# A change to a kernel

A Trainium2 kernel in raw Bass. Each change is traced through the code before it is run; then its result is given, and at the end why.

## The inputs

From the reference program:

~~~python
kernel_name = 'mk_conv_seq_d1_conv_nhwc256_r2_4ada1e'
~~~

The reference program's inputs, by name, type and shape:

~~~text
x: float32 [16, 32, 32, 128]
L0_conv_ln_gamma: float32 [128]
L0_conv_ln_beta: float32 [128]
L0_conv_mlp_w1: float32 [32, 4]
L0_conv_mlp_b1: float32 [32]
L0_conv_mlp_w2: float32 [4, 32]
L0_conv_mlp_b2: float32 [4]
L0_conv_in_w: float32 [256, 128]
L0_conv_in_b: float32 [256]
L0_conv_gru_wih_f: float32 [384, 256]
L0_conv_gru_whh_f: float32 [384, 128]
L0_conv_gru_bih_f: float32 [384]
L0_conv_gru_bhh_f: float32 [384]
L0_conv_gru_wih_b: float32 [384, 256]
L0_conv_gru_whh_b: float32 [384, 128]
L0_conv_gru_bih_b: float32 [384]
L0_conv_gru_bhh_b: float32 [384]
L0_conv_out_w: float32 [128, 256]
L0_conv_out_b: float32 [128]
~~~

## The kernel

This version passes the check below.

~~~python
from contextlib import ExitStack
import concourse.bass as bass
from concourse import mybir
P = 128
B, H, WD, C = 16, 32, 32, 128
L = H * WD
DI = 2 * C
HID = 128
TB = 8
NBLK = L // TB
RING = 2 * TB
COLS = 2 * B
TPP = L // P
EDGE = 2 * TB
EARLY = 16
SLOTS = 4
JA = 1
N_PE = 14
BIG = 1.5 * 2.0 ** 12
NORM_MIN = 2.0 ** 5
TOP = 2.0 ** 14
EPS = 1e-5
F32 = mybir.dt.float32
BF16 = mybir.dt.bfloat16
F16 = mybir.dt.float16
I32 = mybir.dt.int32
ALU = mybir.AluOpType
ACT = mybir.ActivationFunctionType
AX = mybir.AxisListType.X
G_R, G_Z, G_N, G_HN = range(4)
C_IDENT = 0
C_LEFT = C_IDENT + P
C_LEFT_EDGE = C_LEFT + P
C_RIGHT = C_LEFT_EDGE + P
C_RIGHT_EDGE = C_RIGHT + P
C_DIFF = C_RIGHT_EDGE + P
C_RESIZE = C_DIFF + P
C_WEIGHTS = C_RESIZE + P
C_POOL = C_WEIGHTS + 3 * TPP
C_IND = C_POOL + 3 * TPP * 4
C_END = C_IND + 2 * P
def shape_constants():
    import numpy as np
    t = np.zeros((P, C_END), np.float32)
    t[:, C_IDENT:C_IDENT + P] = np.eye(P)
    resize = np.zeros((H, H))
    taps = np.zeros((WD, 3))
    edge = np.full(H, 3.0)
    edge[[0, H - 1]] = 2.0
    for i in range(H):
        src = min(max((i + 0.5) * (H + 2) / H - 0.5, 0.0), H + 1)
        lo = int(np.floor(src))
        w = src - lo
        for k, v in ((lo, 1.0 - w), (min(lo + 1, H + 1), w)):
            row = k - 1
            taps[i, row - i + 1] += v
            row = -row if row < 0 else (2 * (H - 1) - row if row > H - 1 else row)
            resize[row, i] += v
    pool_h = resize @ edge
    share = 1.0 / (9.0 * H * WD)
    per_row = P // H
    weights = t[:, C_WEIGHTS:C_WEIGHTS + 3 * TPP].reshape(P, 3, TPP)
    pool = np.zeros((P, 3, TPP, 4))
    for p in range(P):
        h, k = divmod(p, per_row)
        if k > 0:
            t[p - 1, C_LEFT + p] = 1.0
        else:
            t[p, C_LEFT_EDGE + p] = 1.0
        if k < per_row - 1:
            t[p + 1, C_RIGHT + p] = 1.0
        else:
            t[p, C_RIGHT_EDGE + p] = 1.0
        if 0 < h < H - 1:
            t[p + per_row, C_DIFF + p] = 1.0 / C
            t[p - per_row, C_DIFF + p] = -1.0 / C
        for h2 in range(H):
            t[p, C_RESIZE + h2 * per_row + k] = resize[h, h2] / C
        for j in range(TPP):
            w = k * TPP + j
            weights[p, :, j] = taps[w]
            pool[p, 0, j, 0] = pool_h[h] * edge[w] * share / C
            pool[p, 1, j, 1] = edge[h] * pool_h[w] * share
            pool[p, 0:2, j, 2] = 0.5 * pool[p, 0:2, j, 0:2].sum(-1)
            pool[p, 2, j, 3] = edge[h] * edge[w] * share
    t[:, C_WEIGHTS:C_WEIGHTS + 3 * TPP] = weights.reshape(P, 3 * TPP)
    t[:, C_POOL:C_POOL + 3 * TPP * 4] = pool.reshape(P, 3 * TPP * 4)
    ind = t[:, C_IND:C_IND + 2 * P].reshape(P, TB, 2, B)
    for part in range(3):
        for d in range(2):
            ind[3 * d + part, :, d, :] = 1.0
    t[:, C_IND:C_IND + 2 * P] = ind.reshape(P, 2 * P)
    return t
def build(nc, x, gamma, beta, w1t, b1, w2t, b2, in_w, in_b, wiht, whht, bih, bhh, outwt, out_b, consts, out):
    ctx = ExitStack()
    def sb(name, shape, dt=F32):
        return ctx.enter_context(nc.sbuf_tensor(name, shape, dt))
    def sem(name):
        return ctx.enter_context(nc.semaphore(name))
    seq = sb("seq", [P, B, L])
    big = sb("big", [P, L * B])
    seq_v = big[:, :].rearrange("c (b t) -> c b t", b=B)
    tiles = big[:, :].rearrange("p (k c) -> p k c", c=C)
    xin = sb("xin", [P, SLOTS, TPP, C])
    stats = sb("stats", [P, SLOTS, TPP, 6])
    moments = sb("moments", [P, SLOTS, TPP, 2])
    std = sb("std", [P, SLOTS, TPP])
    rstd = sb("rstd", [P, SLOTS, TPP])
    shift = sb("shift", [P, SLOTS, TPP])
    gamma_row = sb("gamma_row", [P, C])
    gray_rows = sb("gray_rows", [B, L])
    pick = sb("pick", [P, 2 * B - 1])
    gray = sb("gray", [P, B, TPP + 2])
    ones = sb("ones", [P, P])
    gb = sb("gb", [P, 2])
    eps = sb("eps", [P, 1])
    table = sb("table", [P, 1])
    con = sb("con", [P, C_END])
    ind = sb("ind", [6, 2 * P], BF16)
    inw = sb("inw", [P, DI // P, C])
    inb = sb("inb", [P, DI // P])
    wih = sb("wih", [P, 2, DI // P, 3 * HID])
    whh = sb("whh", [P, 2, 3 * HID])
    wsplit = sb("wsplit", [P, 3, 2, 3 * HID], F16)
    square = sb("square", [P, 2 * 3 * HID])
    sums = sb("sums", [P, 1])
    norm = sb("norm", [P, 2])
    scale = sb("scale", [P, 2])
    sk = sb("sk", [P, 2])
    usual = sb("usual", [1, 1], I32)
    wcomb = sb("wcomb", [P, 2, 3 * HID])
    outw = sb("outw", [P, 2, C])
    weighted = wih.rearrange("p d k m -> p (d k m)")[:, 0:TPP * C].rearrange("p (j c) -> p j c", c=C)
    bfold = sb("bfold", [P, 2, 3])
    bih_col = sb("bih_col", [P, 2, 3])
    bhh_col = sb("bhh_col", [P, 2, 3])
    bias_col = sb("bias_col", [P, 9])
    bias_bf = sb("bias_bf", [P, 3, 9], BF16)
    bias_part = sb("bias_part", [P, 9 * 3])
    bias6 = sb("bias6", [6, 4 * HID], BF16)
    obias = sb("obias", [3, C], BF16)
    ones3 = sb("ones3", [3, P], BF16)
    mlp1 = sb("mlp1", [4, 32])
    mlpb1 = sb("mlpb1", [32, 1])
    mlp2 = sb("mlp2", [32, 4])
    mlpb2 = sb("mlpb2", [P, 4])
    room = xin[:, 0].rearrange("p j c -> p (j c)")
    vert = room[:, 0:B * (TPP + 2)].rearrange("p (b j) -> p b j", b=B)
    wide = xin[:, 1].rearrange("p j c -> p (j c)").rearrange("p (k b j) -> p k b j", k=8, b=B)
    horiz, across = wide[:, 0], wide[:, 1]
    taps = wide[:, 2:5]
    turned_gap = wide[:, 5]
    scores = sb("scores", [4, B])
    hid1 = sb("hid1", [32, B])
    terms = sb("terms", [32, 4, B])
    lg = sb("lg", [P, 4, B])
    peak = sb("peak", [P, B])
    total_p = sb("total_p", [P, B])
    below = sb("below", [P, 3, B])
    mask = sb("mask", [P, B], I32)
    state = sb("state", [P, 2, RING + 1, 3 * B])
    drive = sb("drive", [P, 2, 3 * COLS])
    halves = sb("halves", [P, 2, 2, 2, B], F16)
    rpair = sb("rpair", [P, 2, 2 * COLS])
    gain = sb("gain", [P, 2, 3 * COLS])
    pair = [ctx.enter_context(nc.psum_tensor(f"bank{i}", [P, 1024], F32)) for i in range(4)]
    bank = [pair[i // 2][:, 512 * (i % 2):512 * (i % 2 + 1)] for i in range(8)]
    R, Z = bank[0:2], bank[2:4]
    NX = (bank[4:6], bank[6:8])
    Y = [R[q][:, 2 * P:4 * P] for q in range(2)]
    def candidate_of(q, e, d):
        return NX[q][d][:, 2 * P + 2 * B * e:2 * P + 2 * B * (e + 1)]
    w_in = sem("w_in")
    proj_in = sem("proj_in")
    whh_in = sem("whh_in")
    first_in = sem("first_in")
    x_in = [sem(f"x_in{q}") for q in range(SLOTS)]
    stats_set = sem("stats_set")
    moments_set = sem("moments_set")
    std_set = sem("std_set")
    rstd_set = sem("rstd_set")
    shift_set = sem("shift_set")
    xhat_act = sem("xhat_act")
    xhat_pool = sem("xhat_pool")
    raw_gray = sem("raw_gray")
    gray_sum = sem("gray_sum")
    gray_copied = sem("gray_copied")
    gray_turned = sem("gray_turned")
    select_rest = sem("select_rest")
    fold_set = sem("fold_set")
    link_g = sem("link_g")
    xT_set = sem("xT_set")
    seq_set = sem("seq_set")
    w_mm = sem("w_mm")
    link_v = sem("link_v")
    bias_split = sem("bias_split")
    bias_mm = sem("bias_mm")
    bias_rows = sem("bias_rows")
    cast_set = sem("cast_set")
    eps_set = sem("eps_set")
    gray_mm = sem("gray_mm")
    gray_set = sem("gray_set")
    halo_mm = sem("halo_mm")
    halo_set = sem("halo_set")
    diff_mm = sem("diff_mm")
    horiz_set = sem("horiz_set")
    vert_set = sem("vert_set")
    resize_mm = sem("resize_mm")
    gap_set = sem("gap_set")
    terms_set = sem("terms_set")
    high_set = sem("high_set")
    weights_set = sem("weights_set")
    scores_mm = sem("scores_mm")
    scores_set = sem("scores_set")
    hid_mm = sem("hid_mm")
    hid_set = sem("hid_set")
    logits_mm = sem("logits_mm")
    logits_set = sem("logits_set")
    exp_set = sem("exp_set")
    select_done = sem("select_done")
    init_done = sem("init_done")
    reset_pre = [sem(f"reset_pre{d}") for d in range(2)]
    update_pre = [sem(f"update_pre{d}") for d in range(2)]
    reset_and_hn = [sem(f"reset_and_hn{d}") for d in range(2)]
    update_ready = [sem(f"update_ready{d}") for d in range(2)]
    cand_pre = [sem(f"cand_pre{d}") for d in range(2)]
    state_ready = [sem(f"state_ready{d}") for d in range(2)]
    halves_ready = [sem(f"halves_ready{d}") for d in range(2)]
    drive_ready = [sem(f"drive_ready{d}") for d in range(2)]
    square_set = sem("square_set")
    norm_mm = sem("norm_mm")
    norm_set = sem("norm_set")
    scale_set = sem("scale_set")
    y_ready = sem("y_ready")
    y_used = sem("y_used")
    tile_in0 = sem("tile_in0")
    tile_in1 = sem("tile_in1")
    out_done = sem("out_done")
    tile_in = (tile_in0, tile_in1)
    x_tok = x.rearrange("b h w c -> b (h w) c")
    out_tok = out.rearrange("b h w c -> b (h w) c")
    x_part = x_tok.rearrange("b (p j) c -> b p (j c)", j=TPP)
    N_PARAM = 10
    N_PROJ = 4
    N_REC = 2
    N_FIRST = 4
    def xhat_slot(n):
        return n % SLOTS if n < B - 1 else (n + 1) % SLOTS
    def place(s, d):
        return s if d == 0 else TB - 1 - s
    def state_of(r, d):
        return state[:, d, r // TB * TB + place(r % TB, d), :].rearrange("p (n k) -> p n k", k=3)
    def thirds_of(t, e, d):
        return t[:, e, 3 * B * d:3 * B * (d + 1)].rearrange("p (n k) -> p n k", k=3)
    def tile_of(k):
        early = k if k < EARLY else k - (NBLK - 2 * EARLY)
        return xin[:, early // TPP, early % TPP, :] if min(k, NBLK - 1 - k) < EARLY else tiles[:, k, :]
    block = ctx.enter_context(nc.Block())
    @block.sync
    def _(sp):
        def load_image(n):
            if n >= SLOTS:
                sp.wait_ge(xT_set, n + (1 - SLOTS))
            sp.dma_start(xin[:, n % SLOTS].rearrange("p j c -> p (j c)"), x_part[n]).then_inc(x_in[n % SLOTS], 16)
        load_image(0)
        load_image(1)
        for dst, src in ((con[:, 0:P], consts[:, 0:P]), (gb[:, 0:1], gamma), (gb[:, 1:2], beta),
                         (gamma_row[:, :], gamma.rearrange("c a -> a c").to_broadcast((P, C)))):
            sp.dma_start(dst, src).then_inc(first_in, 16)
        for dst, src in ((inw[:, :, :], in_w.rearrange("(k p) c -> p k c", p=P)), (inb[:, :], in_b),
                         (wih[:, 0], wiht[0].rearrange("(k p) m -> p k m", p=P)),
                         (wih[:, 1], wiht[1].rearrange("(k p) m -> p k m", p=P))):
            sp.dma_start(dst, src).then_inc(proj_in, 16)
        load_image(2)
        load_image(3)
        for d in range(2):
            sp.dma_start(whh[:, d], whht[d]).then_inc(whh_in, 16)
        params = (
            (mlp1[:, :], w1t), (mlpb1[:, :], b1), (mlp2[:, :], w2t),
            (mlpb2[:, :], b2.to_broadcast((P, 4))),
            (bih_col[:, :, :], bih), (bhh_col[:, :, :], bhh), (bias_col[:, 8:9], out_b),
            (outw[:, 0], outwt[0:HID]), (outw[:, 1], outwt[HID:2 * HID]),
            (con[:, P:C_END], consts[:, P:C_END]),
        )
        assert len(params) == N_PARAM
        for n in range(SLOTS, B):
            load_image(n)
            if n >= SLOTS + 2:
                for dst, src in params[(n - SLOTS) - 2:(n - SLOTS) - 1]:
                    sp.dma_start(dst, src).then_inc(w_in, 16)
        sp.wait_ge(select_done, 1)
        def tile_rows(t, k):
            return t[:, k * TB:(k + 1) * TB, :].rearrange("b s c -> s b c")
        def load_tiles(k, q, wait):
            if wait is not None:
                sp.wait_ge(y_used, wait)
            for kk in (k, k * -1 + (NBLK - 1)):
                sp.dma_start(tile_of(kk), tile_rows(x_tok, kk)).then_inc(tile_in[q], 16)
        load_tiles(0, 0, None)
        load_tiles(1, 1, None)
        for i in range(1, NBLK // 4):
            for q in range(2):
                if i * 2 + q == EARLY:
                    sp.wait_ge(select_rest, 1)
                load_tiles(i * 2 + q, q, i * 4 + (2 * q - 2))
        for i in range(NBLK // 4, NBLK // 2):
            for q in range(2):
                for d in range(2):
                    k = i * 2 + q
                    kk = k if d == 0 else k * -1 + (NBLK - 1)
                    sp.wait_ge(y_used, i * 4 + (2 * q + d + 1))
                    sp.dma_start(tile_rows(out_tok, kk), tile_of(kk)).then_inc(out_done, 16)
        sp.wait_ge(out_done, 16 * NBLK)
    N_INIT = 15
    @block.gpsimd
    def _(g):
        g.memset(ones[:, :], 1.0).then_inc(init_done, 1)
        g.memset(pick[:, 0:B - 1], 0.0).then_inc(init_done, 1)
        g.memset(pick[:, B - 1:B], 1.0).then_inc(init_done, 1)
        g.memset(pick[:, B:2 * B - 1], 0.0).then_inc(init_done, 1)
        g.memset(rpair[:, :, :], 0.0).then_inc(init_done, 1)
        for e in range(2):
            thirds = gain[:, e, :].rearrange("p (n k) -> p n k", k=3)
            g.memset(thirds[:, :, 0], 0.0).then_inc(init_done, 1)
            g.memset(thirds[:, :, 2], 1.0).then_inc(init_done, 1)
            thirds = drive[:, e, :].rearrange("p (n k) -> p n k", k=3)
            g.memset(thirds[:, :, 1], 0.0).then_inc(init_done, 1)
            g.memset(thirds[:, :, 2], -BIG).then_inc(init_done, 1)
        g.memset(halves[:, :, :, :, :], 0.0).then_inc(init_done, 1)
        g.memset(state[:, :, RING, :], 0.0).then_inc(init_done, 1)
        def normalise(n):
            q, to = n % SLOTS, xhat_slot(n)
            g.wait_ge(shift_set, n + 1)
            if to != q:
                g.wait_ge(xT_set, n + (2 - SLOTS))
            for j in range(JA, TPP):
                ins = g.tensor_scalar(xin[:, to, j, :], xin[:, q, j, :], rstd[:, q, j:j + 1], shift[:, q, j:j + 1],
                                      ALU.mult, ALU.add)
            ins.then_inc(xhat_pool, 1)
        g.wait_ge(first_in, 16 * N_FIRST)
        for n in range(B):
            normalise(n)
        links = [0]
        def link(ins):
            links[0] += 1
            ins.then_inc(link_g, 1)
            g.wait_ge(link_g, links[0])
        g.wait_ge(w_in, 16 * N_PARAM)
        g.wait_ge(fold_set, 1)
        total = bias_col[:, 0:8].rearrange("p (g d) -> p d g", d=2)
        link(g.tensor_tensor(total[:, :, 0:3], bfold[:, :, :], bih_col[:, :, :], ALU.add))
        link(g.tensor_tensor(total[:, :, 0:2], total[:, :, 0:2], bhh_col[:, :, 0:2], ALU.add))
        link(g.tensor_copy(total[:, :, 3], bhh_col[:, :, 2]))
        g.wait_ge(scale_set, 1)
        link(g.tensor_scalar(bias_col[:, 0:8], bias_col[:, 0:8], sk[:, 0:1], None, ALU.mult))
        for k in range(3):
            link(g.tensor_copy(bias_bf[:, k, :], bias_col[:, :]))
            if k < 2:
                link(g.tensor_tensor(bias_col[:, :], bias_col[:, :], bias_bf[:, k, :], ALU.subtract))
        g.tensor_copy(bias_part[:, :].rearrange("p (n k) -> p k n", k=3), bias_bf[:, :, :]).then_inc(bias_split, 1)
        g.tensor_copy(ind[:, :], con[0:6, C_IND:C_IND + 2 * P]).then_inc(cast_set, 1)
    @block.scalar
    def _(act):
        def deviation(n):
            q = n % SLOTS
            act.wait_ge(moments_set, n + 1)
            act.activation(std[:, q, :], moments[:, q, :, 1], ACT.Sqrt, bias=eps[:, 0:1]).then_inc(std_set, 1)
        def normalise(n):
            q, to = n % SLOTS, xhat_slot(n)
            act.wait_ge(shift_set, n + 1)
            if to != q:
                act.wait_ge(xT_set, n + (2 - SLOTS))
            for j in range(JA):
                ins = act.activation(xin[:, to, j, :], xin[:, q, j, :], ACT.Identity,
                                     bias=shift[:, q, j:j + 1], scale=rstd[:, q, j:j + 1])
            ins.then_inc(xhat_act, 1)
        def evacuate_rows(n):
            act.wait_ge(xT_set, n + 1)
            act.activation(seq[:, n, :].rearrange("c (p j) -> c p j", j=TPP),
                           pair[n % 2][:, :].rearrange("c (j p) -> c p j", j=TPP),
                           ACT.Identity, bias=gb[:, 1:2], scale=gb[:, 0:1]).then_inc(seq_set, 1)
        def evacuate_columns(n):
            act.activation(seq_v[:, n, :].rearrange("c (m j h) -> c j m h", m=WD // TPP, j=TPP),
                           pair[n % 2][:, :].rearrange("c (j h m) -> c j m h", j=TPP, m=WD // TPP),
                           ACT.Identity, bias=gb[:, 1:2], scale=gb[:, 0:1]).then_inc(seq_set, 1)
        act.wait_ge(eps_set, 1)
        act.activation(table[:, :], eps[:, :], ACT.Sqrt)
        deviation(0)
        act.wait_ge(first_in, 16 * N_FIRST)
        w_all = whh[:, :, :].rearrange("p d n -> p (d n)")
        parts = [wsplit[:, k].rearrange("p d n -> p (d n)") for k in range(3)]
        for n in range(B):
            normalise(n)
            if n == N_PE + 1:
                act.wait_ge(gray_mm, N_PE)
                act.copy(gray_rows[:, :], pair[2][0:B, :]).then_inc(gray_copied, 1)
            if n > 0:
                evacuate_rows(n - 1)
            if n < B - 1:
                deviation(n + 1)
            if n > 0:
                evacuate_columns(n - 1)
            if n == 4:
                act.wait_ge(whh_in, 16 * N_REC)
                act.activation(square[:, :], w_all, ACT.Square, accum_out=sums[:, 0:1]).then_inc(square_set, 1)
            if n == 5:
                act.wait_ge(w_mm, 1)
                for d in range(2):
                    ins = act.copy(bfold[:, d, :], bank[6 + d][:, 3 * HID:3 * HID + 3])
                ins.then_inc(fold_set, 1)
            if n == 7:
                act.wait_ge(norm_mm, 1)
                act.activation(norm[:, 0:1], bank[6][:, 500:501], ACT.Sqrt).then_inc(norm_set, 1)
            if n == 9:
                act.wait_ge(scale_set, 1)
                act.activation(parts[0], w_all, ACT.Identity, scale=sk[:, 0:1]).then_inc(high_set, 1)
            if n == 10:
                act.activation(parts[2], w_all, ACT.Identity, scale=sk[:, 1:2]).then_inc(weights_set, 1)
            if n in (11, 12):
                d = n - 11
                act.activation(wcomb[:, d, :], bank[6 + d][:, 0:3 * HID], ACT.Identity,
                               scale=sk[:, 0:1]).then_inc(fold_set, 1)
        evacuate_rows(B - 1)
        evacuate_columns(B - 1)
        act.wait_ge(bias_mm, 1)
        act.copy(bias6[:, :], bank[0][0:6, :])
        act.copy(obias[:, :], bank[1][0:3, 0:C]).then_inc(bias_rows, 1)
        act.wait_ge(logits_set, 1)
        act.activation(lg[:, :, :], lg[:, :, :], ACT.Exp).then_inc(exp_set, 1)
        act.activation(table[:, :], eps[:, :], ACT.Sigmoid)
        act.wait_ge(init_done, N_INIT)
        def body(base, inverse, negative):
            for r in range(RING):
                q, s, e = r // TB, r % TB, r % 2
                turn = base + (r + 1)
                for d in range(2):
                    at = place(s, d) * COLS + d * B
                    act.wait_ge(reset_pre[d], turn)
                    act.activation(rpair[:, e, 2 * B * d:2 * B * (d + 1)].rearrange("p (n k) -> p n k", k=2)[:, :, 1],
                                   R[q][:, at:at + B], ACT.Sigmoid, scale=inverse).then_inc(reset_and_hn[d], 1)
                    act.wait_ge(update_pre[d], turn)
                    act.activation(thirds_of(gain, e, d)[:, :, 1],
                                   Z[q][:, at:at + B], ACT.Sigmoid, scale=negative).then_inc(update_ready[d], 1)
                    act.wait_ge(cand_pre[d], turn)
                    act.activation(thirds_of(drive, e, d)[:, :, 0],
                                   candidate_of(q, e, d).rearrange("p (n k) -> p n k", k=2)[:, :, 1],
                                   ACT.Tanh, scale=negative).then_inc(drive_ready[d], 1)
        def recurrence(inverse, negative):
            for i in range(L // RING):
                body(i * RING, inverse, negative)
        is_usual = act.value_load(usual[0:1, 0:1], min_val=0, max_val=1)
        with act.If(is_usual == 1):
            recurrence(NORM_MIN / TOP, -NORM_MIN / TOP)
        with act.Else():
            recurrence(scale[:, 0:1], scale[:, 1:2])
    @block.tensor
    def _(pe):
        identity = con[:, C_IDENT:C_IDENT + P]
        def one(out, w, m, start=True):
            return nc.tensor.matmul(out, w, m, start=start, stop=True, skip_group_check=True)
        def transposes(n):
            pe.wait_ge(xhat_pool, n + 1)
            pe.wait_ge(xhat_act, n + 1)
            if n >= 2:
                pe.wait_ge(seq_set, 2 * n - 2)
            for j in range(TPP):
                ins = nc.tensor.transpose(pair[n % 2][:, j * P:(j + 1) * P], xin[:, xhat_slot(n), j, :], identity)
            ins.then_inc(xT_set, 1)
        def gray_image(n):
            pe.wait_ge(seq_set, 2 * n + 1)
            for k in range(2):
                ins = one(bank[4 + k][0:B, :], pick[:, B - 1 - n:2 * B - 1 - n], seq[:, n, 512 * k:512 * (k + 1)], start=(n == 0))
            ins.then_inc(gray_mm, 1)
        def products(d, k):
            return nc.tensor.matmul(bank[6 + d][:, 0:3 * HID], inw[:, k, :], wih[:, d, k, :],
                                    start=(k == 0), stop=(k == DI // P - 1), skip_group_check=True)
        def folded(d, g):
            for k in range(DI // P):
                ins = nc.tensor.matmul(bank[6 + d][:, 3 * HID + g:3 * HID + g + 1],
                                       wih[:, d, k, g * HID:(g + 1) * HID], inb[:, k:k + 1],
                                       start=False, stop=(k == DI // P - 1), skip_group_check=True)
            return ins
        pe.wait_ge(first_in, 16 * N_FIRST)
        for n in range(B):
            transposes(n)
            if n == 1:
                pe.wait_ge(init_done, N_INIT)
            if 0 < n < N_PE:
                gray_image(n - 1)
            if n == N_PE - 1:
                gray_image(n)
            if n < 2:
                pe.wait_ge(proj_in, 16 * N_PROJ)
                for k in range(DI // P):
                    products(n, k)
            if 2 <= n < 4:
                for g in range(3):
                    ins = folded(n - 2, g)
                if n == 3:
                    ins.then_inc(w_mm, 1)
            if n == 6:
                pe.wait_ge(square_set, 1)
                one(bank[6][:, 500:501], ones[:, :], sums[:, :], start=False).then_inc(norm_mm, 1)
            if n == N_PE:
                pe.wait_ge(gray_copied, 1)
                for j in range(TPP):
                    ins = nc.tensor.transpose(bank[4][:, j * B:(j + 1) * B], gray_rows[:, j::TPP], con[0:B, C_IDENT:C_IDENT + B])
                ins.then_inc(gray_turned, 1)
        def matrix(at):
            return con[:, at:at + P]
        halo = bank[5][:, 0:2 * B].rearrange("p (e b) -> p e b", e=2)
        across_v = bank[5][:, P:P + B * (TPP + 2)]
        across_h = bank[4][:, 2 * P:3 * P]
        pe.wait_ge(w_in, 16 * N_PARAM)
        pe.wait_ge(gray_sum, 1)
        pe.wait_ge(gray_set, 1)
        one(halo[:, 0, :], matrix(C_LEFT), gray[:, :, TPP])
        one(halo[:, 0, :], matrix(C_LEFT_EDGE), gray[:, :, 2], start=False)
        one(halo[:, 1, :], matrix(C_RIGHT), gray[:, :, 1])
        one(halo[:, 1, :], matrix(C_RIGHT_EDGE), gray[:, :, TPP - 1], start=False).then_inc(halo_mm, 1)
        pe.wait_ge(halo_set, 1)
        one(across_v, matrix(C_DIFF), gray[:, :, :].rearrange("p b j -> p (b j)")).then_inc(diff_mm, 1)
        pe.wait_ge(horiz_set, 1)
        one(across_h, matrix(C_RESIZE), horiz.rearrange("p b j -> p (b j)")).then_inc(resize_mm, 1)
        def pooled(which, values, first=False):
            for j in range(TPP):
                at = C_POOL + (which * TPP + j) * 4
                ins = one(bank[2][0:4, 0:B], con[:, at:at + 4], values[:, :, j], start=first and j == 0)
            return ins
        pe.wait_ge(seq_set, 2 * B)
        pooled(0, horiz, first=True)
        pe.wait_ge(vert_set, 1)
        pooled(1, vert[:, :, 1:TPP + 1])
        pe.wait_ge(bias_split, 1)
        for g in range(4):
            nc.tensor.transpose(bank[0][0:6, g * HID:(g + 1) * HID], bias_part[:, 6 * g:6 * g + 6], identity)
        nc.tensor.transpose(bank[1][0:3, 0:C], bias_part[:, 24:27], identity).then_inc(bias_mm, 1)
        pe.wait_ge(gap_set, 1)
        pooled(2, turned_gap).then_inc(scores_mm, 1)
        pe.wait_ge(scores_set, 1)
        one(bank[3][0:32, 0:B], mlp1[:, :], scores[:, :]).then_inc(hid_mm, 1)
        pe.wait_ge(terms_set, 1)
        one(bank[3][:, P:P + 4 * B], ones[0:32, :], terms[:, :, :].rearrange("k c b -> k (c b)")).then_inc(logits_mm, 1)
        pe.wait_ge(fold_set, 3)
        def mm(o, w, m, start=False):
            return nc.tensor.matmul(o, w, m, start=start, stop=True, skip_group_check=True)
        def nx(q, d):
            return NX[q][d][:, 0:2 * P].rearrange("p (s b k) -> p s b k", s=TB, k=2)
        def gate(banks, q):
            return banks[q][:, 0:TB * COLS].rearrange("p (s d b) -> p s d b", s=TB, d=2)
        def fill_bias(q, which):
            bk = (R if which == G_R else Z)[q]
            return mm(bk[:, 0:2 * TB * B], bias6[:, which * HID:(which + 1) * HID], ind[:, :], start=True)
        def fill_bias_half(q, which, d):
            k = 0 if which == G_HN else 1
            return mm(nx(q, d)[:, :, :, k], bias6[:, which * HID:(which + 1) * HID],
                      ind[:, :].rearrange("p (s d b) -> p s d b", s=TB, d=2)[:, :, d, :],
                      start=(which == G_HN))
        def fill_input(q, kblk, g, d):
            kk = kblk if d == 0 else NBLK - 1 - kblk
            src = seq[:, :, kk * TB:(kk + 1) * TB].rearrange("c b s -> c s b")
            w = wcomb[:, d, g * HID:(g + 1) * HID]
            if g == G_N:
                return mm(nx(q, d)[:, :, :, 1], w, src)
            return mm(gate(R if g == G_R else Z, q)[:, :, d, :], w, src)
        FILL_BIAS = [(fill_bias, G_R), (fill_bias_half, G_HN, 0), (fill_bias, G_Z), (fill_bias_half, G_HN, 1),
                     None, (fill_bias_half, G_N, 0), (fill_bias_half, G_N, 1), None]
        FILL_INPUT = [None, None, (G_R, 0), (G_R, 1), (G_Z, 0), (G_Z, 1), (G_N, 0), (G_N, 1)]
        def project(q, d, start=False):
            h = state[:, d, q * TB:(q + 1) * TB, :].rearrange("p s (b k) -> p (s b) k", k=3)[:, :, 1]
            return mm(Y[q][:, d * C:(d + 1) * C], h, outw[:, d, :], start=start)
        def output_bias(q):
            return mm(Y[q][:, 0:C], ones3[:, :], obias[:, :])
        def step(base, r, d):
            q, s, e = r // TB, r % TB, r % 2
            low, high = halves[:, 1 - e, d, 0, :], halves[:, 1 - e, d, 1, :]
            at = place(s, d)
            out_of = {G_R: gate(R, q)[:, at, d, :], G_Z: gate(Z, q)[:, at, d, :], G_N: nx(q, d)[:, at, :, 0]}
            def run(g, parts):
                for k, h in parts:
                    ins = mm(out_of[g], wsplit[:, k, d, g * HID:(g + 1) * HID], h)
                return ins
            if base + r > 0:
                pe.wait_ge(halves_ready[d], base + r)
            o, others = 1 - d, base + (r + d)
            alone = isinstance(base, int) and base + r + d == 0
            if not alone:
                pe.wait_ge(reset_and_hn[o], 2 * others)
            parts = ((0, high), (1, high), (2, low))
            run(G_R, parts).then_inc(reset_pre[d], 1)
            run(G_N, parts).then_inc(reset_and_hn[d], 1)
            if not alone:
                pe.wait_ge(update_ready[o], others)
            run(G_Z, parts).then_inc(update_pre[d], 1)
        def body(base, kblk, last=False):
            for r in range(RING):
                q, s = r // TB, r % TB
                filling = not (last and q == 1)
                done = kblk + q - 1
                step(base, r, 0)
                if filling and FILL_BIAS[s] is not None:
                    fill, *what = FILL_BIAS[s]
                    fill(1 - q, *what)
                if s == 4 and done >= 0:
                    output_bias(1 - q).then_inc(y_ready, 1)
                step(base, r, 1)
                if s == 0 and done >= 0:
                    if done > 0:
                        pe.wait_ge(y_used, 2 * done)
                    project(1 - q, 0, start=not filling)
                if s == 1 and done >= 0:
                    project(1 - q, 1)
                if filling and FILL_INPUT[s] is not None:
                    fill_input(1 - q, kblk + (q + 1), *FILL_INPUT[s])
        pe.wait_ge(bias_rows, 1)
        pe.wait_ge(cast_set, 2)
        pe.wait_ge(weights_set, 2)
        pe.wait_ge(init_done, N_INIT)
        for g in (G_R, G_Z):
            fill_bias(0, g)
        for g in (G_HN, G_N):
            for d in range(2):
                fill_bias_half(0, g, d)
        pe.wait_ge(select_done, 1)
        for g in (G_R, G_N, G_Z):
            fill_input(0, 0, g, 0)
        for g in (G_R, G_N, G_Z):
            fill_input(0, 0, g, 1)
        for i in range(L // RING - 1):
            body(i * RING, i * 2)
        body(L - RING, NBLK - 2, last=True)
        for d in range(2):
            pe.wait_ge(state_ready[d], L)
        pe.wait_ge(y_used, 2 * (NBLK - 1))
        project(1, 0, start=True)
        project(1, 1)
        output_bias(1).then_inc(y_ready, 1)
    @block.vector
    def _(dve):
        v = nc.vector
        links = [0]
        def link(ins):
            links[0] += 1
            ins.then_inc(link_v, 1)
            dve.wait_ge(link_v, links[0])
        v.memset(ones3[:, :], 1.0).then_inc(cast_set, 1)
        v.memset(eps[:, :], EPS).then_inc(eps_set, 1)
        def statistics(n):
            q = n % SLOTS
            dve.wait_ge(x_in[q], 16 * (n // SLOTS) + 16)
            for j in range(TPP):
                ins = v.bn_stats(out=stats[:, q, j, :], in_=xin[:, q, j, :])
            ins.then_inc(stats_set, 1)
            dve.wait_ge(stats_set, n + 1)
            for j in range(TPP):
                ins = v.bn_aggr(out=moments[:, q, j, :], in_=stats[:, q, j, :])
            ins.then_inc(moments_set, 1)
        def scales(n):
            q = n % SLOTS
            dve.wait_ge(std_set, n + 1)
            v.reciprocal(rstd[:, q, :], std[:, q, :]).then_inc(rstd_set, 1)
            dve.wait_ge(rstd_set, n + 1)
            dve.wait_ge(moments_set, n + 1)
            v.scalar_tensor_tensor(out=shift[:, q, :], in0=moments[:, q, :, 0], scalar=-1.0, in1=rstd[:, q, :],
                                   op0=ALU.mult, op1=ALU.mult).then_inc(shift_set, 1)
        def raw_gray_sums(n):
            q = n % SLOTS
            dve.wait_ge(moments_set, n + 1)
            for j in range(TPP):
                ins = v.scalar_tensor_tensor(out=weighted[:, j, :], in0=xin[:, q, j, :], scalar=moments[:, q, j, 0:1],
                                             in1=gamma_row[:, :], op0=ALU.subtract, op1=ALU.mult,
                                             accum_out=gray[:, n, 1 + j:2 + j])
            ins.then_inc(raw_gray, 1)
        def weight_scale():
            dve.wait_ge(norm_set, 1)
            link(v.tensor_scalar(norm[:, 0:1], norm[:, 0:1], NORM_MIN, None, ALU.max))
            link(v.tensor_scalar(norm[:, 1:2].bitcast(I32), norm[:, 0:1].bitcast(I32), 0x7F800000, None, ALU.bitwise_and))
            v.tensor_scalar(scale[:, 0:1], norm[:, 1:2], 1.0 / TOP, None, ALU.mult)
            link(v.tensor_scalar(scale[:, 1:2], norm[:, 1:2], -1.0 / TOP, None, ALU.mult))
            v.reciprocal(sk[:, :], scale[:, :])
            v.tensor_scalar(usual[:, :], norm[0:1, 1:2], NORM_MIN, None, ALU.is_le).then_inc(scale_set, 1)
        for n in range(B):
            statistics(n)
            if n == N_PE:
                dve.wait_ge(first_in, 16 * N_FIRST)
                dve.wait_ge(w_mm, 1)
                raw_gray_sums(n)
            scales(n)
            if n == 8:
                weight_scale()
        dve.wait_ge(raw_gray, 1)
        raw_gray_sums(B - 1)
        dve.wait_ge(raw_gray, B - N_PE)
        v.tensor_tensor(gray[:, N_PE:B, 1:TPP + 1], gray[:, N_PE:B, 1:TPP + 1], rstd[:, N_PE % SLOTS:N_PE % SLOTS + B - N_PE, :],
                        ALU.mult).then_inc(gray_sum, 1)
        dve.wait_ge(gray_turned, 1)
        v.tensor_copy(gray[:, 0:N_PE, 1:TPP + 1],
                      bank[4][:, 0:TPP * B].rearrange("p (j b) -> p b j", b=B)[:, 0:N_PE, :]).then_inc(gray_set, 1)
        def absolute(dst, src):
            return v.scalar_tensor_tensor(out=dst, in0=src, scalar=-1.0, in1=src, op0=ALU.mult, op1=ALU.max)
        dve.wait_ge(halo_mm, 1)
        v.tensor_copy(gray[:, :, 0::TPP + 1].rearrange("p b e -> p e b"),
                      bank[5][:, 0:2 * B].rearrange("p (e b) -> p e b", e=2)).then_inc(halo_set, 1)
        dve.wait_ge(halo_set, 1)
        link(v.tensor_tensor(across, gray[:, :, 2:TPP + 2], gray[:, :, 0:TPP], ALU.subtract))
        absolute(horiz, across).then_inc(horiz_set, 1)
        dve.wait_ge(diff_mm, 1)
        link(v.tensor_copy(vert[:, :, :], bank[5][:, P:P + B * (TPP + 2)].rearrange("p (b j) -> p b j", b=B)))
        absolute(vert, vert).then_inc(vert_set, 1)
        dve.wait_ge(vert_set, 1)
        for k in range(3):
            tap = con[:, C_WEIGHTS + k * TPP:C_WEIGHTS + (k + 1) * TPP].unsqueeze(1).to_broadcast([P, B, TPP])
            ins = v.tensor_tensor(taps[:, k], vert[:, :, k:k + TPP], tap, ALU.mult)
        link(ins)
        link(v.tensor_tensor(taps[:, 0], taps[:, 0], taps[:, 1], ALU.add))
        link(v.tensor_tensor(taps[:, 0], taps[:, 0], taps[:, 2], ALU.add))
        dve.wait_ge(resize_mm, 1)
        link(v.tensor_tensor(across, bank[4][:, 2 * P:3 * P].rearrange("p (b j) -> p b j", b=B), taps[:, 0], ALU.subtract))
        absolute(turned_gap, across).then_inc(gap_set, 1)
        dve.wait_ge(high_set, 1)
        v.scalar_tensor_tensor(out=wsplit[:, 1].rearrange("p d n -> p (d n)"), in0=whh[:, :, :].rearrange("p d n -> p (d n)"),
                               scalar=sk[:, 0:1], in1=wsplit[:, 0].rearrange("p d n -> p (d n)"),
                               op0=ALU.mult, op1=ALU.subtract).then_inc(weights_set, 1)
        dve.wait_ge(scores_mm, 1)
        v.tensor_copy(scores[:, :], bank[2][0:4, 0:B]).then_inc(scores_set, 1)
        dve.wait_ge(hid_mm, 1)
        link(v.tensor_scalar(hid1[:, :], bank[3][0:32, 0:B], mlpb1[:, 0:1], 0.0, ALU.add, ALU.max))
        v.tensor_tensor(terms[:, :, :], hid1[:, :].unsqueeze(1).to_broadcast([32, 4, B]),
                        mlp2[:, :].unsqueeze(2).to_broadcast([32, 4, B]), ALU.mult).then_inc(terms_set, 1)
        dve.wait_ge(logits_mm, 1)
        link(v.tensor_tensor(lg[:, :, :], bank[3][:, P:P + 4 * B].rearrange("p (c b) -> p c b", c=4),
                             mlpb2[:, :].unsqueeze(2).to_broadcast([P, 4, B]), ALU.add))
        link(v.tensor_reduce(peak[:, :], lg[:, :, :].rearrange("p c b -> p b c"), AX, ALU.max))
        v.tensor_tensor(lg[:, :, :], lg[:, :, :], peak[:, :].unsqueeze(1).to_broadcast([P, 4, B]), ALU.subtract).then_inc(logits_set, 1)
        dve.wait_ge(exp_set, 1)
        link(v.tensor_reduce(total_p[:, :], lg[:, :, :].rearrange("p c b -> p b c"), AX, ALU.add))
        link(v.reciprocal(total_p[:, :], total_p[:, :]))
        link(v.tensor_tensor(lg[:, :, :], lg[:, :, :], total_p[:, :].unsqueeze(1).to_broadcast([P, 4, B]), ALU.mult))
        v.tensor_tensor(below[:, 0, :], lg[:, 0, :], lg[:, 1, :], ALU.is_lt)
        link(v.tensor_tensor(below[:, 1, :], lg[:, 2, :], lg[:, 3, :], ALU.max))
        link(v.tensor_tensor(below[:, 2, :], below[:, 1, :], lg[:, 1, :], ALU.is_le))
        link(v.tensor_tensor(mask[:, :], below[:, 0, :], below[:, 2, :], ALU.mult))
        dve.wait_ge(seq_set, 2 * B)
        def select(t0, t1):
            return v.copy_predicated(seq[:, :, t0:t1], mask[:, :].unsqueeze(2).to_broadcast([P, B, t1 - t0]),
                                     seq_v[:, :, t0:t1])
        select(0, EDGE)
        select(L - EDGE, L).then_inc(select_done, 1)
        dve.wait_ge(init_done, N_INIT)
        def add_output(j, d):
            dve.wait_ge(y_ready, j + 1)
            dve.wait_ge(tile_in[j % 2], min(32 * (j // 2 + 1), 8 * NBLK))
            kk = j if d == 0 else NBLK - 1 - j
            t = tile_of(kk)
            v.tensor_tensor(t, Y[j % 2][:, d * C:(d + 1) * C], t, ALU.add).then_inc(y_used, 1)
        def candidate(base, r, d):
            q, s, e = r // TB, r % TB, r % 2
            turn = base + (r + 1)
            at = place(s, d) * 2 * B
            dve.wait_ge(reset_and_hn[d], 2 * turn)
            v.tensor_tensor_scan(candidate_of(q, e, d),
                                 rpair[:, e, 2 * B * d:2 * B * (d + 1)], NX[q][d][:, at:at + 2 * B], 0.0,
                                 ALU.mult, ALU.add).then_inc(cand_pre[d], 1)
        def new_state(base, r, d):
            e, cols = r % 2, slice(3 * B * d, 3 * B * (d + 1))
            ring = r // TB * TB + place(r % TB, d)
            turn = base + (r + 1)
            dve.wait_ge(drive_ready[d], 2 * turn - 1)
            if turn == 1:
                dve.wait_ge(update_ready[d], turn)
            v.tensor_tensor_scan(state[:, d, ring, :], gain[:, e, cols], drive[:, e, cols], 0.0,
                                 ALU.mult, ALU.subtract).then_inc(state_ready[d], 1)
        def split_state(base, r, d):
            e = r % 2
            new = state_of(r, d)
            dve.wait_ge(state_ready[d], base + (r + 1))
            slot = r // TB * TB + place(r % TB, d)
            both = state[:, d, slot::RING - slot, 1::3]
            v.scalar_tensor_tensor(out=halves[:, e, d, :, :], in0=new[:, :, 2].unsqueeze(1).to_broadcast([P, 2, B]),
                                   scalar=-BIG, in1=both, op0=ALU.add, op1=ALU.subtract).then_inc(halves_ready[d], 1)
        def hold_state(base, r, d):
            e = r % 2
            old = state_of((r - 1) % RING, d)
            dve.wait_ge(update_ready[d], base + (r + 1))
            v.scalar_tensor_tensor(out=thirds_of(drive, e, d)[:, :, 1], in0=thirds_of(gain, e, d)[:, :, 1], scalar=-1.0,
                                   in1=old[:, :, 1], op0=ALU.add, op1=ALU.mult).then_inc(drive_ready[d], 1)
        SELECT_AT = (0, 1, 2, 3, 4, 6)
        SHARE = (0, 10, 20, 31)
        def select_piece(kblk, n):
            side, third = n % 2, n // 2
            t0, t1 = (EDGE + kblk * SHARE[-1] + SHARE[third + k] for k in range(2))
            return select(t0, t1) if side == 0 else select(L - t1, L - t0)
        def body(base, kblk):
            for r in range(RING):
                q, s = r // TB, r % TB
                candidate(base, r, 0)
                if base + r > 0:
                    hold_state(base, r, 0)
                if s in (5, 7) and kblk + q > 0:
                    add_output(kblk + q - 1, (s - 5) // 2)
                if kblk + q < EARLY and s in SELECT_AT:
                    ins = select_piece(kblk + q, SELECT_AT.index(s))
                    if kblk + q == EARLY - 1 and s == SELECT_AT[-1]:
                        ins.then_inc(select_rest, 1)
                new_state(base, r, 0)
                candidate(base, r, 1)
                split_state(base, r, 0)
                if base + r > 0:
                    hold_state(base, r, 1)
                new_state(base, r, 1)
                split_state(base, r, 1)
        for i in range(L // RING):
            body(i * RING, i * 2)
        for d in range(2):
            add_output(NBLK - 1, d)
    ctx.close()
def kernel(x, L0_conv_ln_gamma, L0_conv_ln_beta, L0_conv_mlp_w1, L0_conv_mlp_b1, L0_conv_mlp_w2, L0_conv_mlp_b2,
           L0_conv_in_w, L0_conv_in_b, L0_conv_gru_wih_f, L0_conv_gru_whh_f, L0_conv_gru_bih_f, L0_conv_gru_bhh_f,
           L0_conv_gru_wih_b, L0_conv_gru_whh_b, L0_conv_gru_bih_b, L0_conv_gru_bhh_b, L0_conv_out_w, L0_conv_out_b):
    import numpy as np
    import concourse.bacc as bacc
    from concourse.bass_utils import run_bass_kernel_spmd
    def both(f, b):
        return np.stack([np.asarray(f), np.asarray(b)])
    def turned(a):
        return np.ascontiguousarray(np.swapaxes(np.asarray(a), -1, -2))
    def column(a):
        return np.asarray(a)[:, None]
    arrays = {
        "x": x, "gamma": column(L0_conv_ln_gamma), "beta": column(L0_conv_ln_beta),
        "w1t": turned(L0_conv_mlp_w1), "b1": column(L0_conv_mlp_b1), "w2t": turned(L0_conv_mlp_w2), "b2": np.asarray(L0_conv_mlp_b2)[None, :],
        "in_w": L0_conv_in_w, "in_b": turned(np.asarray(L0_conv_in_b).reshape(DI // P, P)),
        "wiht": turned(both(L0_conv_gru_wih_f, L0_conv_gru_wih_b)),
        "whht": turned(both(L0_conv_gru_whh_f, L0_conv_gru_whh_b)),
        "bih": both(L0_conv_gru_bih_f, L0_conv_gru_bih_b).reshape(2, 3, HID).transpose(2, 0, 1),
        "bhh": both(L0_conv_gru_bhh_f, L0_conv_gru_bhh_b).reshape(2, 3, HID).transpose(2, 0, 1),
        "outwt": turned(L0_conv_out_w), "out_b": column(L0_conv_out_b), "consts": shape_constants(),
    }
    nc = bacc.Bacc("TRN2", target_bir_lowering=False, num_devices=1)
    fed, aps = {}, []
    for name, a in arrays.items():
        a = np.ascontiguousarray(a)
        fed[f"in_{name}"] = a
        aps.append(nc.dram_tensor(f"in_{name}", a.shape, mybir.dt.from_np(a.dtype), kind="ExternalInput").ap())
    aps.append(nc.dram_tensor("out", (B, H, WD, C), F32, kind="ExternalOutput").ap())
    build(nc, *aps)
    got = run_bass_kernel_spmd(nc, [fed], core_ids=[0])
    return got.results[0]["out"]
~~~

## The check

Each version is built for the chip and then run in the instruction-level simulator with its race detector on. The run must end, and the outputs must be finite and agree with the reference within bounds. A version can fail by a data race, a semaphore race, a deadlock, NaN or inf, wrong values, a read of memory that it has not written, or a refusal by the build. The simulator fills memory that was never written with NaN and refuses most reads of bytes that still belong to an earlier tile.

## Change 1, to the kernel above

~~~diff
--- before.py
+++ after.py
@@ -629,12 +629,12 @@
         for i in range(L // RING - 1):
             body(i * RING, i * 2)
         body(L - RING, NBLK - 2, last=True)
+        pe.wait_ge(y_used, 2 * (NBLK - 1))
+        mm(Y[0][:, 0:C], ones3[:, :], obias[:, :], start=True)
         for d in range(2):
             pe.wait_ge(state_ready[d], L)
-        pe.wait_ge(y_used, 2 * (NBLK - 1))
-        project(1, 0, start=True)
-        project(1, 1)
-        output_bias(1).then_inc(y_ready, 1)
+            h = state[:, d, TB:RING, :].rearrange("p s (b k) -> p (s b) k", k=3)[:, :, 1]
+            mm(Y[0][:, d * C:(d + 1) * C], h, outw[:, d, :]).then_inc(y_ready, 1)
     @block.vector
     def _(dve):
         v = nc.vector
@@ -747,12 +747,12 @@
         select(0, EDGE)
         select(L - EDGE, L).then_inc(select_done, 1)
         dve.wait_ge(init_done, N_INIT)
-        def add_output(j, d):
-            dve.wait_ge(y_ready, j + 1)
+        def add_output(j, d, last=False):
+            dve.wait_ge(y_ready, NBLK + d if last else j + 1)
             dve.wait_ge(tile_in[j % 2], min(32 * (j // 2 + 1), 8 * NBLK))
             kk = j if d == 0 else NBLK - 1 - j
             t = tile_of(kk)
-            v.tensor_tensor(t, Y[j % 2][:, d * C:(d + 1) * C], t, ALU.add).then_inc(y_used, 1)
+            v.tensor_tensor(t, Y[0 if last else j % 2][:, d * C:(d + 1) * C], t, ALU.add).then_inc(y_used, 1)
         def candidate(base, r, d):
             q, s, e = r // TB, r % TB, r % 2
             turn = base + (r + 1)
@@ -812,7 +812,7 @@
         for i in range(L // RING):
             body(i * RING, i * 2)
         for d in range(2):
-            add_output(NBLK - 1, d)
+            add_output(NBLK - 1, d, last=True)
     ctx.close()
 def kernel(x, L0_conv_ln_gamma, L0_conv_ln_beta, L0_conv_mlp_w1, L0_conv_mlp_b1, L0_conv_mlp_w2, L0_conv_mlp_b2,
            L0_conv_in_w, L0_conv_in_b, L0_conv_gru_wih_f, L0_conv_gru_whh_f, L0_conv_gru_bih_f, L0_conv_gru_bhh_f,
~~~

### Trace

1. The diff, hunk by hunk.
 - Hunk 1, tensor queue tail. The `y_used` wait moves in front of the `state_ready` waits. The bias matmul becomes the first of the group, with `start=True`, and goes to `Y[0][:, 0:C]`. One matmul per direction follows into `Y[0]`, each after its own `state_ready[d]` wait and each with its own `y_ready` increment. `project(1, ...)` and `output_bias(1)` leave, so bank 1 is no longer used here.
 - Hunk 2, `add_output` on the vector queue. A `last` flag selects the wait `NBLK + d` and the buffer `Y[0]`.
 - Hunk 3 passes `last=True` for j = 127. SBUF tiles, semaphore objects and shapes are unchanged.

2. Numbers. L = 1024, TB = 8, NBLK = 128, RING = 16, so there are 64 bodies. `Y[0]` is `R[0][:, 256:512]`, the upper half of bank 0 in `pair[0]`. Direction 0 owns columns 256:384 of that bank and direction 1 owns 384:512. Both cover all 128 partitions, so they share the bank and all four quadrants.

3. Does the `y_ready` count fit? In the first body `done = kblk + q - 1` is -1 for q = 0, so nothing is posted. For q = 1, `done` = 0 and `output_bias(1 - q).then_inc(y_ready, 1)` makes 1. A middle body with kblk = 64 posts `done` = 63 and 64, reaching 64 and 65. The last body, kblk = 126, posts 125 and 126, so the count stands at 127. The new tail makes 128 after direction 0 and 129 after direction 1. `add_output(127, d, last=True)` waits for 128 and 129. The counts match, and all increments come from the one tensor queue, whose matmuls the Trainium skill's TensorE page says complete in program order.

4. Can the moved `y_used` wait block? It asks for 2·127 = 254. Each `add_output` posts 1; j = 0..126 over two directions gives 254. The last of these is `add_output(126, 1)` at r = 15 in the last body (s = 7). It needs `y_ready` 127, posted at r = 12, and earlier vector work that needs only the steps of r = 15. The tensor queue has issued all of `body(L - RING, NBLK - 2, last=True)` before reaching the wait. It ends.

5. Does the bias matmul damage a live result in bank 0? Output 126 lives in `Y[0]`: at q = 1 of the last body `project(1 - q, 0, start=not filling)` starts it there. Its two readers are `add_output(126, 0)` and `add_output(126, 1)`, and 254 covers both. The gate columns 0:256 of bank 0 were last read by the scalar queue at r = 7. The tensor queue waited for later `reset_and_hn` values after that, so those reads are over. No fill goes to bank 0 because `filling` is false at q = 1. The bias matmul is safe.

6. Are the accumulation bits right? `start=True` with 128 output partitions clears bank 0 in all quadrants and writes columns 256:384. The direction-0 matmul then adds onto the bias. The direction-1 matmul finds clear bits in 384:512 and overwrites. The passing order put the bias into `Y[q][:, 0:C]` only, so each output block still gets the bias once. The sums are right.

7. Operands. `ones3[:, :]` and `obias[:, :]` are both BF16 with 3 partitions, as in `output_bias`. `h` is `state[:, d, TB:RING, :]`, every third column starting at 1, giving 8·16 = 128 columns, the same expression `project` forms for q = 1. `outw[:, d, :]` is F32 like `state`. All names are in scope, and `mm` accepts `start`.

8. Is `state` complete for each read? For direction 0, slots 8..15 are written by `new_state` at r = 8..15, the last posting `state_ready[0]` = 1024. Direction 1 fills the same range in reverse through `place`, and its own 1024 closes it. The loop takes the waits separately, and each matmul reads only its own `d`. This closes.

9. Who orders the final readers and writers of bank 0? Vector order at r = 15: `new_state(base, 15, 0)`, `candidate(base, 15, 1)`, `split_state(base, 15, 0)`, `hold_state(base, 15, 1)`, `new_state(base, 15, 1)`, `split_state(base, 15, 1)`, then `add_output(127, 0, last=True)`.
 The direction-0 matmul can start once `state_ready[0]` is 1024, in the middle of that list, and posts `y_ready` = 128. The direction-1 matmul starts only once `new_state(base, 15, 1)` posts `state_ready[1]` = 1024.
 `add_output(127, 0)` asks only `dve.wait_ge(y_ready, NBLK + d ...)` = 128, plus a `tile_in` value long met. So after `new_state(base, 15, 1)` two streams run: the tensor queue writes `Y[0][:, 128:256]` in bank 0, and the vector queue, after one short `split_state`, reads `Y[0][:, 0:128]` in bank 0.

10. Does anything else hold them apart? The vector read would need 129 to follow the matmul; it has 128. The matmul would need a `y_used` of 255 to follow the read; its last such wait is 254. `split_state` in between waits on `state_ready[1]`, a vector increment, and so says nothing about the tensor queue. The byte ranges are disjoint, but the Trainium skill's PSUM page says that a TensorE write and a VectorE read of one bank and quadrant collide even at disjoint columns, are not arbitrated, and must be guarded by bank. The pair is unordered.

11. Is the same overlap present in the old tail? There `y_ready` rose to 128 only on `output_bias(1)`, after both projections, so both vector reads followed every write to bank 1. In the body, `add_output` sits at s = 5 and 7, after `output_bias` at s = 4, and later writes to that bank follow `halves_ready` from a `split_state` issued after the read. Splitting the increment per direction removes that separation.

12. Remaining places. `add_output(127, 1)` waits for 129, so it follows the direction-1 matmul. The store loop counts `y_used` up to 256 as before.

13. Weighing. Counts, waits, values and operands all hold, with no path to a hang. The one fault is the unordered pair in bank 0: the direction-1 matmul write against `add_output(127, 0)`. Its absence of order holds on every schedule; the actual overlap in time is likely, since both become ready within one short vector instruction of each other. The forecast is a PSUM bank conflict reported as a data race.

Verdict before the run: it fails with a data race (chance of passing: 10 in 100).

### Result

The version failed with a data race.

~~~text
PsumBankConflict: PSUM bank conflict (core 0): DVE READ(bank0) and the earlier PE WRITE(bank0) both use PSUM bank 0, partitions 0-31, and nothing orders them: the earlier instruction is PE instruction #20570 and engine DVE is only synchronized with PE instructions through #20569.
Prior Instruction I-52370 :  PE Matmult wait:S[state_ready1]>=1024 out=[dt.float32@bank0_set+384:[[1024, 128], [1, 128]]] in=[dt.float32@outw_set+128:[[256, 128], [1, 128]], dt.float32@state_set+1201:[[1632, 128], [3, 128]]] start_tensor_calc=False stop_tensor_calc=True tile_size=(128, 128) tile_position=(0, 0)  update:S[y_ready]++1
Current Instruction I-70075 : DVE TensorTensor wait:S[tile_in1]>=1024 out=[dt.float32@xin_set+3968:[[4096, 128], [1, 128]]] in=[dt.float32@bank0_set+256:[[1024, 128], [1, 128]], dt.float32@xin_set+3968:[[4096, 128], [1, 128]]] op=AluOpType.add  update:S[y_used]++1
~~~

## Trying a fix

Steps 9 and 10 found it: PE #20570, the `state_ready1` matmul at `bank0_set+384`, against the DVE read at `bank0_set+256`, synchronized through #20569. Waiting for 129 would undo the split signal. Direction 1 needs its own bank: `Y[1]`, free after output 125.

~~~diff
--- before.py
+++ after.py
@@ -635,5 +635,5 @@
             pe.wait_ge(state_ready[d], L)
             h = state[:, d, TB:RING, :].rearrange("p s (b k) -> p (s b) k", k=3)[:, :, 1]
-            mm(Y[0][:, d * C:(d + 1) * C], h, outw[:, d, :]).then_inc(y_ready, 1)
+            mm(Y[d][:, d * C:(d + 1) * C], h, outw[:, d, :], start=(d == 1)).then_inc(y_ready, 1)
     @block.vector
     def _(dve):
@@ -753,5 +753,5 @@
             kk = j if d == 0 else NBLK - 1 - j
             t = tile_of(kk)
-            v.tensor_tensor(t, Y[0 if last else j % 2][:, d * C:(d + 1) * C], t, ALU.add).then_inc(y_used, 1)
+            v.tensor_tensor(t, Y[d if last else j % 2][:, d * C:(d + 1) * C], t, ALU.add).then_inc(y_used, 1)
         def candidate(base, r, d):
             q, s, e = r // TB, r % TB, r % 2
~~~

The direction-1 write now uses bank 1 while `add_output(127, 0)` reads bank 0. Counts stay 128 and 129. The new risk is bank 1: its output readers are covered by 254, and its last gate reads precede the `Tanh` increments behind `state_ready[1]` = 1024. `start=True` there overwrites old bits; direction 0 still adds onto its bias. No second fault is visible, so a pass is very likely. Chance of passing: 94 in 100.

The patched version passed the check.

The run confirms that the check finds no conflict or wrong value once direction 1 writes `Y[1]`; the patched version was not run on a chip. The patch cures the fault and adds no wait: the add that waits for 128 keeps its early start beside the direction-1 matmul. It gives up only the single group in bank 0. The forecast's "overwrites old bits" is loose: `start=True` clears the written-bits of bank 1, so the matmul overwrites what output 125 left in its columns instead of adding to it.

## Why change 1 failed

The deciding rule is on the Trainium skill's PSUM page: a TensorE write and a VectorE read that nothing orders must be kept apart by bank and quadrant, not by address. In the passing kernel both projections preceded `output_bias(1).then_inc(y_ready, 1)`, so 128 covered every write. A chip would be harmed whenever the two accesses overlap: the page records `PSUM_COLLISION` and wrong read data. That was not run here.

The trace in hindsight. Steps 9 and 10 decided it, and step 11 correctly found the old protection, the single increment after both projections. The recount holds: 127 after the body, then 128 and 129; 254 for `y_used` before the tail and 256 at the end. The patched version keeps the moved bias matmul, the 254 wait and the per-direction increments, so in the simulator it settles the doubts of steps 3 to 8, except step 6's claim that the direction-1 matmul overwrites clear bits in bank 0, since that matmul now opens its own group in bank 1. How often the two accesses overlap in time on a chip, which step 13 calls likely, was not run.

To carry over. When one completion increment covering several matmuls is split so that a reader can start earlier, check whether the matmuls still outstanding write the bank and quadrants being read. Disjoint columns do not separate TensorE from VectorE or ScalarE there.
